# A change to a kernel

A Trainium2 kernel in raw Bass. Each change is traced through the code before it is run; then its result is given, and at the end why.

## The inputs

From the reference program:

~~~python
kernel_name = 'mk_early_fusion_d2_tok_img512_r4_1bf166'
~~~

The reference program's inputs, by name, type and shape:

~~~text
x: float32 [32, 3, 96, 96]
txt: float32 [32, 77, 128]
L0_tok_W_main: float32 [64, 768]
L0_tok_b_main: float32 [64]
L0_tok_W_sx: float32 [16, 768]
L0_tok_b_sx: float32 [16]
L0_tok_W_sy: float32 [16, 768]
L0_tok_b_sy: float32 [16]
L0_tok_ln_g: float32 [128]
L0_tok_ln_b: float32 [128]
L0_attn_qkv1_w: float32 [128, 384]
L0_attn_qkv2_w: float32 [128, 384]
L0_attn_proj_w: float32 [128, 128]
L0_attn_conv1_w: float32 [16, 6]
L0_attn_conv1_b: float32 [16]
L0_attn_conv2_w: float32 [4, 16]
L0_attn_conv2_b: float32 [4]
L0_attn_chain_logit: float32 []
L0_ffn_Wg: float32 [128, 8]
L0_ffn_W1: float32 [8, 128, 256]
L0_ffn_b1: float32 [8, 256]
L0_ffn_W2: float32 [8, 256, 128]
L0_ffn_b2: float32 [8, 128]
L1_attn_Wq: float32 [128, 128]
L1_attn_bq: float32 [128]
L1_attn_Wk: float32 [128, 128]
L1_attn_bk: float32 [128]
L1_attn_Wv: float32 [128, 128]
L1_attn_bv: float32 [128]
L1_attn_Wo: float32 [128, 128]
L1_attn_bo: float32 [128]
L1_attn_rel_k: float32 [137, 16]
L1_attn_rel_v: float32 [137, 16]
L1_ffn_router_w: float32 [128, 8]
L1_ffn_router_b: float32 [8]
L1_ffn_Wi: float32 [8, 128, 512]
L1_ffn_Wh: float32 [8, 128, 512]
L1_ffn_b: float32 [8, 512]
L1_ffn_Wo: float32 [8, 128, 128]
L1_ffn_bo: float32 [8, 128]
~~~

## The kernel

This version passes the check below. Parts that the changes do not touch are left out, as marked.

~~~python
from contextlib import ExitStack, contextmanager
import numpy as np
import concourse.bass as bass
from concourse import mybir
F32 = mybir.dt.float32
F16 = mybir.dt.float16
ALU = mybir.AluOpType
ACT = mybir.ActivationFunctionType
AX_X = mybir.AxisListType.X
B = 32
NT = 36
TX = 77
N = NT + TX
D = 128
# ... lines 15 to 19 left out
class Steps:
    def __init__(self, engine, sem, loop=0, per=0):
        self.engine, self.sem, self.base, self.per, self.n = engine, sem, loop * per, per, 0
    def done(self, instruction):
        instruction.then_inc(self.sem, 1)
        self.n += 1
        self.engine.wait_ge(self.sem, self.base + self.n)
    def close(self):
        assert self.n == self.per, (self.n, self.per)
class Phase:
# ... lines 30 to 37 left out
    def sb(self, name, shape, dtype=F32):
        return self.ctx.enter_context(self.nc.sbuf_tensor(f"{self.name}_{name}", shape, dtype))
    def sem(self, name):
        self.sems.append(self.nc.alloc_semaphore(f"{self.name}_{name}"))
        return self.sems[-1]
# ... lines 43 to 46 left out
def signal(engine, instruction, sem, count):
    instruction.then_inc(sem, 1)
    engine.wait_ge(sem, count)
def after(engine, sem, count):
    if count > 0:
        engine.wait_ge(sem, count)
def ln_tiles(ph, tag, parts):
    return {n: ph.sb(f"{tag}_{n}", [parts, B, 6] if n == "stats" else [parts, B])
            for n in ("stats", "sum", "diff", "var", "std", "rstd", "offset")}
def ln_variance(dve, steps, t, images, var_ready):
    st = t["stats"][:, images]
    dve.tensor_tensor(t["sum"][:, images], st[:, :, 1], st[:, :, 4], ALU.add).then_inc(steps.sem, 1)
    dve.tensor_tensor(t["diff"][:, images], st[:, :, 1], st[:, :, 4], ALU.subtract).then_inc(steps.sem, 1)
    steps.n += 2
    steps.done(dve.tensor_tensor(t["var"][:, images], st[:, :, 2], st[:, :, 5], ALU.add))
    steps.done(dve.scalar_tensor_tensor(t["diff"][:, images], t["diff"][:, images], D / 4.0, t["diff"][:, images], ALU.mult, ALU.mult))
    dve.tensor_tensor(t["var"][:, images], t["diff"][:, images], t["var"][:, images], ALU.add).then_inc(var_ready, 1)
def ln_scale(dve, steps, t, images, scale_ready):
# ... lines 65 to 78 stand in the diff
        with ph.block() as block:
            @block.vector
            def _(dve):
                steps = Steps(dve, s["dve_step"])
                def statistics(g, which):
                    for i in which:
                        dve.bn_stats(t["stats"][:, M * g + i, :], h[:, M * g + i, :]).then_inc(s["stats_done"], 1)
                def scale(g):
                    dve.wait_ge(s["std_ready"], g + 1)
                    ln_scale(dve, steps, t, images(g), s["scale_ready"])
                    dve.wait_ge(s["scale_ready"], g + 1)
                    for b in range(M * g + BY_ACT, M * g + M):
                        dve.tensor_scalar(hn[:, b, :], h[:, b, :], t["rstd"][:, b:b + 1], t["offset"][:, b:b + 1],
                                          ALU.mult, ALU.add).then_inc(s["by_dve"], 1)
                for g in range(G):
                    statistics(g, range(0, 3))
                    if g:
                        scale(g - 1)
                    statistics(g, range(3, M))
                    dve.wait_ge(s["stats_done"], M * (g + 1))
                    ln_variance(dve, steps, t, images(g), s["var_ready"])
# ... lines 100 to 105 stand in the diff
                        if i < BY_ACT:
                            pe.wait_ge(s["by_act"], BY_ACT * g + i + 1)
                        else:
                            pe.wait_ge(s["by_dve"], BY_DVE * g + i - BY_ACT + 1)
# ... lines 110 to 115 stand in the diff
                    act.wait_ge(s["var_ready"], g + 1)
                    act.activation(t["std"][:, images(g)], t["var"][:, images(g)], ACT.Sqrt, bias=eps[0:N], scale=1.0 / D)\
                       .then_inc(s["std_ready"], 1)
                root(0)
                for g in range(G):
                    act.wait_ge(s["scale_ready"], g + 1)
                    for b in range(M * g, M * g + BY_ACT):
                        act.activation(hn[:, b, :], h[:, b, :], ACT.Identity, bias=t["offset"][:, b:b + 1],
                                       scale=t["rstd"][:, b:b + 1]).then_inc(s["by_act"], 1)
                    if g + 1 < G:
                        root(g + 1)
                    for k in range(2 * g, 2 * g + 2):
                        act.wait_ge(s["turned"], k + 1)
                        act.activation(hT[:, 4 * k:4 * k + 4, :], ps[:, k, 0:4 * N].rearrange("p (b n) -> p b n", n=N),
                                       ACT.Copy).then_inc(s["moved"], 1)
                act.wait_ge(s["moved"], B // 4)
def front(nc, h, hT, ps, ident, eps, dram, next_loads, w_chain, next_in):
    CW, M, G, PARTS = 14, 8, B // 8, 4
    COLS = M * NT
    with Phase(nc, "front") as ph:
        sb = ph.sb
        xv, xh = sb("xv", [128, 3, B * 6, CW]), sb("xh", [128, 3, B, CW, 6])
        w_main, w_x, w_y = sb("w_main", [128, 2, 3, 64]), sb("w_x", [128, PARTS, 3, 32]), sb("w_y", [128, PARTS, 3, 32])
        bias, gain, shift = sb("bias", [D, 1]), sb("gain", [NT, D]), sb("shift", [NT, D])
# ... lines 140 to 146 stand in the diff
        txt_in = [ph.sem(f"txt_in{g}") for g in range(G)]
        def images(g):
            return slice(M * g, M * g + M)
        with ph.block() as block:
            @block.sync
            def _(sp):
                sp.dma_start(w_x[:], dram["tok_w_x"]).then_inc(s["weights_in"], 16)
                for g in range(G):
                    rows = slice(6 * M * g, 6 * M * (g + 1))
                    sp.dma_start(xv[:, :, rows, :], dram["x_v"][:, :, rows, :]).then_inc(x_in[g], 16)
                    if g == 0:
                        sp.dma_start(w_y[:], dram["tok_w_y"]).then_inc(s["weights_in"], 16)
# ... lines 159 to 167 stand in the diff
                sp.dma_start(w_chain[:], dram["la_chain"].partition_broadcast(N)).then_inc(next_in, 16)
            @block.tensor
            def _(pe):
                def embed(g, steps):
                    for i in steps:
# ... lines 173 to 183 left out
                    if last:
                        mm.then_inc(s["tokens_made"], 1)
                def turn_tokens(g):
                    pe.wait_ge(s["tokT_ready"], g + 1)
                    after(pe, s["tok_normed"], M * (g - 1))
                    for i in range(M):
                        tr = pe.transpose(ps[0:NT, 2 + 2 * (g % 2) + i // 4, i % 4 * D:(i % 4 + 1) * D],
                                          tokT[:, g % 2, i * NT:(i + 1) * NT], ident[:])
                    tr.then_inc(s["tok_turned"], 1)
                def turn_rows(g):
                    for half in range(2):
                        after(pe, s["hT_ready"], 2 * (g - 1) + half + 1)
                        for i in range(4 * half, 4 * half + 4):
# ... lines 197 to 203 stand in the diff
                    embed(g, range(0, 3))
# ... lines 205 to 215 stand in the diff
                    act.wait_ge(s["tokens_made"], g + 1)
                    after(act, s["tok_turned"], g - 1)
                    act.activation(tokT[:, g % 2], ps[:, g % 2, 0:COLS], ACT.Identity, bias=bias[:]).then_inc(s["tokT_ready"], 1)
                def root(g, t, parts, var, std):
                    act.wait_ge(s[var], g + 1)
                    act.activation(t["std"][:, images(g)], t["var"][:, images(g)], ACT.Sqrt, bias=eps[0:parts], scale=1.0 / D)\
                       .then_inc(s[std], 1)
                def norm_tokens(g):
                    act.wait_ge(s["tok_scale"], g + 1)
                    after(act, s["h_ready"], g - 1)
                    for i in range(M):
                        b = M * g + i
                        act.activation(tok[:, g % 2, i, :], ps[0:NT, 2 + 2 * (g % 2) + i // 4, i % 4 * D:(i % 4 + 1) * D], ACT.Identity,
                                       bias=tok_ln["offset"][:, b:b + 1], scale=tok_ln["rstd"][:, b:b + 1]).then_inc(s["tok_normed"], 1)
                def norm_rows(g):
                    act.wait_ge(s["row_scale"], g + 1)
                    after(act, s["row_turned"], 2 * (g - 1))
                    for i in range(M):
                        b = M * g + i
                        act.activation(hn[:, g % 2, i, :], h[:, b, :], ACT.Identity, bias=row_ln["offset"][:, b:b + 1],
                                       scale=row_ln["rstd"][:, b:b + 1]).then_inc(s["row_normed"], 1)
                def move_rows(g):
                    for half in range(2):
                        act.wait_ge(s["row_turned"], 2 * g + half + 1)
# ... lines 240 to 246 stand in the diff
                    norm_tokens(g)
                    if g + 1 < G:
                        move_tokens(g + 1)
                    if g:
                        root(g - 1, row_ln, N, "row_var", "row_std")
                        norm_rows(g - 1)
                        move_rows(g - 1)
                root(G - 1, row_ln, N, "row_var", "row_std")
                norm_rows(G - 1)
                move_rows(G - 1)
                act.wait_ge(s["hT_ready"], 2 * G)
            @block.vector
            def _(dve):
                tok_steps, row_steps = Steps(dve, s["tok_step"]), Steps(dve, s["row_step"])
                def tok_stats(g):
                    dve.wait_ge(s["tok_turned"], g + 1)
                    for i in range(M):
                        dve.bn_stats(tok_ln["stats"][:, M * g + i, :],
                                     ps[0:NT, 2 + 2 * (g % 2) + i // 4, i % 4 * D:(i % 4 + 1) * D]).then_inc(s["tok_stats"], 1)
                    dve.wait_ge(s["tok_stats"], M * (g + 1))
# ... lines 267 to 269 left out
                def gains(g):
                    dve.wait_ge(s["tok_normed"], M * (g + 1))
                    x = tok[:, g % 2]
                    dve.tensor_tensor(x, x, gain[:].unsqueeze(1).broadcast_to([NT, M, D]), ALU.mult).then_inc(s["gained"], 1)
                def shifts(g):
# ... lines 275 to 281 stand in the diff
                        ln_variance(dve, tok_steps, tok_ln, images(g), s["tok_var"])
                    if g:
                        dve.wait_ge(s["h_ready"], g)
                        dve.wait_ge(txt_in[g - 1], 16)
                        row_stats(g - 1, range(0, 3))
                    if g < G:
                        dve.wait_ge(s["tok_std"], g + 1)
                        ln_scale(dve, tok_steps, tok_ln, images(g), s["tok_scale"])
# ... lines 290 to 300 left out
def logic_attention(nc, h, hT, ps, ident, eps, dram):
    W = H * N
    R, G, C = 16, 7, 6
# ... lines 304 to 306 left out
    CA, CB, GA, X, Y = 0, 2, 4, 6, 7
    SCORED = (1, 3, 4, 6)
    maps = nc.dram_tensor("la_maps", (SAVED, N, C, W), F32, kind="Internal").ap()
    with Phase(nc, "la") as ph:
        sb = ph.sb
# ... lines 312 to 323 left out
        consts_in = ph.sem("consts_in")
# ... lines 325 to 332 left out
        gate = sb("gate", [N, 4, W])
        diff, soft = sb("diff", [N, W]), sb("soft", [N, W])
        mix, ET = sb("mix", [N, 2, W]), sb("ET", [N, W])
        T, ych, yT = sb("T", [N, D]), sb("ych", [128, 4, N]), sb("yT", [128, N])
# ... lines 337 to 343 left out
        s = {n: ph.sem(n) for n in names}
        ring = [ph.sem(f"ring{i}") for i in range(RING)]
        left_in = [ph.sem(f"left_in{i}") for i in range(2)]
        S_saved, ln_saved = ([ph.sem(f"{n}{i}") for i in range(2)] for n in ("S_saved", "ln_saved"))
        gates_in = [ph.sem(f"gates_in{i}") for i in range(2)]
# ... lines 349 to 367 left out
        with ph.block() as block:
# ... lines 369 to 431 left out
            def _(pool):
                pool.memset(left[:], 0.0).then_inc(s["zeroed"], 1)
                for p in PERIODS:
# ... lines 435 to 440 left out
                    if ok(c):
                        after(pool, s["soft_ready"], c)
                        pool.tensor_tensor(diff[:], S[:, c % 4, 1], S[:, c % 4, 0], ALU.subtract).then_inc(s["diff_ready"], 1)
# ... lines 444 to 446 left out
                    if ok(z):
                        for i in range(2):
# ... lines 449 to 451 left out
                            pool.tensor_tensor(by_head(P[:, z % 2, i]), by_head(S[:, z % 4, i]), per_head(top[:, i]),
                                               ALU.subtract).then_inc(s["shifted"], 1)
# ... lines 454 to 458 left out
            def _(pe):
# ... lines 460 to 516 left out
                def values(f):
                    pe.wait_ge(s["S_out"], 2 * min(f + 2, B))
                    pe.matmul(ps[0:N, X, 0:2 * D], hT[:, f, :], w_v[:], start=True, stop=True).then_inc(s["V_made"], 1)
# ... lines 520 to 545 left out
                def chain(b):
                    pe.wait_ge(s["T_ready"], b + 1)
                    attend(X, T[:], PT[:, 0]).then_inc(s["chain_made"], 1)
# ... lines 549 to 563 left out
                pe.wait_ge(consts_in, ALL_IN)
# ... lines 565 to 597 left out
            def _(act):
# ... lines 599 to 624 left out
                def raise_scores(z):
                    act.wait_ge(s["shifted"], 2 * z + 2)
# ... lines 627 to 631 left out
                def softplus(c):
                    act.wait_ge(s["abs_raised"], c + 1)
                    act.activation(soft[:], soft[:], ACT.Ln, bias=one[0:N]).then_inc(s["soft_logged"], 1)
                def log_product(f, i):
# ... lines 636 to 639 left out
                    act.activation(two(to), banks((CB, CA)[i]), ACT.Ln, bias=tiny[0:N]).then_inc(s["ln_ready"], 1)
                act.wait_ge(consts_in, ALL_IN)
# ... lines 642 to 671 left out
            def _(dve):
# ... lines 673 to 687 left out
                def straight_scores(z, i):
# ... lines 689 to 695 left out
                    dve.tensor_reduce(top[:, i], by_head(x), AX_X, ALU.max).then_inc(s["top_ready"], 1)
                def mixing(m, i):
                    A = mix[:, m % 2]
                    S1, S2, chain = S[:, m % 4, 0], S[:, m % 4, 1], Cr[:, m % 3]
                    if i == 1:
# ... lines 701 to 703 left out
                        done = dve.scalar_tensor_tensor(A, gate[:, 2], -0.5, gate[:, 0], ALU.mult, ALU.add)
                    elif i == 2:
                        dve.wait_ge(s["soft_ready"], m + 1)
                        done = dve.scalar_tensor_tensor(soft[:], gate[:, 1], 1.0, soft[:], ALU.add, ALU.mult)
                    elif i == 3:
                        done = dve.scalar_tensor_tensor(chain, gate[:, 3], 1.0, chain, ALU.add, ALU.mult)
                    elif i == 4:
                        dve.wait_ge(s["mix_step"], 5 * m + 3)
                        done = dve.scalar_tensor_tensor(A, A, 0.5, S2, ALU.add, ALU.mult)
                    elif i == 5:
                        dve.wait_ge(s["mix_step"], 5 * m + 4)
                        done = dve.scalar_tensor_tensor(A, S1, 2.0, A, ALU.mult, ALU.add)
                    done.then_inc(s["mix_step"], 1)
# ... lines 717 to 719 left out
                def mix_sum(m):
                    A = mix[:, m % 2]
# ... lines 722 to 724 left out
                    dve.tensor_reduce(mix_top[:], by_head(A), AX_X, ALU.max).then_inc(s["mix_top_step"], 1)
                def mix_shift(m):
                    A = by_head(mix[:, m % 2])
                    dve.wait_ge(s["mix_top_step"], 2 * m + 2)
                    dve.tensor_tensor(A, A, per_head(mix_top[:]), ALU.subtract).then_inc(s["mixed"], 1)
# ... lines 730 to 750 left out
                def transported(f):
                    dve.wait_ge(s["T_made"], f + 1)
                    after(dve, s["chain_made"], f)
                    dve.tensor_scalar(T[:], ps[0:N, X, 0:D], w_chain[:], None, ALU.mult).then_inc(s["T_ready"], 1)
# ... lines 755 to 774 left out
                dve.wait_ge(consts_in, ALL_IN)
# ... lines 776 to 816 left out
def expert_choice(nc, h, hT, ps, ident, eps, dram):
    E, F, TOP, PLACES = 8, 256, 2 * N // 8, 32
    HALF, Q = B // 2, 4
    GROUPS = HALF // Q
    with Phase(nc, "ec") as ph:
        sb = ph.sb
        hn = sb("hn", [N, B, D])
        w_gate = sb("w_gate", [D, E])
# ... lines 825 to 841 stand in the diff
        left, best = sb("left", [128, 2, N]), sb("best", [128, 2, 4, 8])
        above, equal, rank = sb("above", [128, 2, N]), sb("equal", [128, 2, N]), sb("rank", [128, 2, N])
        room, ones = sb("room", [128, 2]), sb("ones", [128, N])
        hot, weighted = sb("hot", [N, 2, E, Q, PLACES]), sb("weighted", [N, 2, E, Q, PLACES])
        chosen_x = sb("chosen_x", [D, 2, E, HALF, PLACES])
# ... lines 847 to 853 stand in the diff
        def images(q):
            return slice(Q * q, Q * q + Q)
        with ph.block() as block:
            @block.tensor
            def _(pe):
                def gather(q):
                    pe.wait_ge(s["hot_ready"], q + 1)
                    after(pe, s["chosen_x_ready"], q)
                    for i in range(Q):
                        mm = pe.matmul(ps[:, i // 2, i % 2 * 256:(i % 2 + 1) * 256], hn[:, Q * q + i, :], hot[:, q % 2, :, i, :],
                                       start=True, stop=True)
                    mm.then_inc(s["gathered"], 1)
                def turn(q):
                    pe.wait_ge(s["weighted_ready"], q + 1)
                    after(pe, s["back_ready"], q)
                    for e in range(E):
                        tr = pe.transpose(ps[:, 2 + e // HB, e % HB * N:(e % HB + 1) * N],
                                          weighted[:, q % 2, e].rearrange("p i s -> p (i s)"), ident[0:N, 0:N])
                    tr.then_inc(s["turned"], 1)
# ... lines 873 to 888 left out
                def put_back(q):
# ... lines 890 to 894 left out
                    after(pe, s["added"], q if q < 5 else q - 1)
                    for e in range(E):
                        for i in range(Q):
                            rows_of = slice(32 * i, 32 * i + 32)
# ... lines 899 to 908 stand in the diff
                                      ident[0:N, 0:N])
                tr.then_inc(s["rows_made"], 1)
                for k in range(2):
                    pe.wait_ge(s["chosen"], k + 1)
                    pe.transpose(ps[0:N, 6 + k, 0:128], rank[:, k, :], ident[:]).then_inc(s["turned_back"], 1)
                pe.wait_ge(s["place_ready"], 2)
# ... lines 915 to 930 left out
            def _(act):
# ... lines 932 to 936 left out
                def raise_hidden(n):
                    for c in range(2):
                        act.wait_ge(s["hid_made"], 2 * n + c + 1)
                        after(act, s["out_made"], n - 1)
                        act.activation(hid[:, n % 2, c, :, 0:TOP], ps[:, 4 + c, 0:HALF * TOP].rearrange("p (i s) -> p i s", s=TOP),
                                       ACT.Gelu, bias=b1[:, n % E, c:c + 1]).then_inc(s["hid_ready"], 1)
                act.wait_ge(s["shifted"], 1)
                act.activation(gate[:], gate[:], ACT.Exp).then_inc(s["raised"], 1)
# ... lines 945 to 952 left out
            def _(dve):
                steps = Steps(dve, s["dve_step"])
                def one_hot(q):
# ... lines 956 to 959 left out
                    signal(dve, dve.tensor_tensor(x, place[:, images(q), :].rearrange("p i e -> p e i").unsqueeze(3).broadcast_to(shape),
                                                  place_no[:].unsqueeze(1).unsqueeze(1).broadcast_to(shape), ALU.is_equal),
                           s["hot_ready"], q + 1)
                    after(dve, s["turned"], q - 1)
                    dve.tensor_tensor(weighted[:, q % 2], x, gate[:, images(q), :].rearrange("p i e -> p e i").unsqueeze(3).broadcast_to(shape),
                                      ALU.mult).then_inc(s["weighted_ready"], 1)
                def take_back(q):
                    dve.wait_ge(s["turned"], q + 1)
                    dve.tensor_copy(back[:, q].rearrange("p (k e) n -> p k (e n)", k=2), ps[:, 2:4, 0:HB * N]).then_inc(s["back_ready"], 1)
                def take_result(n):
                    k, e = n // E, n % E
                    dve.wait_ge(s["out_made"], n + 1)
                    dve.tensor_tensor(result[:, GROUPS * k:GROUPS * (k + 1), e, :], ps[:, 6 + n % 2, :].rearrange("p (g d) -> p g d", d=D),
                                      b2[:, e, :].unsqueeze(1).broadcast_to([128, GROUPS, D]), ALU.add).then_inc(s["out_ready"], 1)
                def add(q):
                    bank = 4 if q in (5, 7) else 0
                    dve.wait_ge(s["put_back"], q + 1)
                    part = h[:, images(q), :]
# ... lines 978 to 987 stand in the diff
                signal(dve, dve.tensor_tensor(gate[:], gate[:], inv[:].unsqueeze(2).broadcast_to(wide), ALU.mult), s["gate_ready"], 1)
                dve.wait_ge(s["rows_made"], 1)
                steps.done(dve.tensor_copy(rows[:], ps[:, 1, 0:2 * N].rearrange("p (k n) -> p k n", k=2)))
                steps.done(dve.tensor_copy(left[:], rows[:]))
                for k in range(2):
                    for r in range(TOP // 8):
                        steps.done(dve.max(best[:, k, r, :], left[:, k, :]))
                        steps.done(dve.match_replace(left[:, k, :], best[:, k, r, :], left[:, k, :], -1.0))
                    steps.done(dve.max(best[:, k, TOP // 8, :], left[:, k, :]))
                    last = best[:, k, TOP // 8, TOP % 8 - 1:TOP % 8]
                    steps.done(dve.tensor_scalar(above[:, k, :], rows[:, k, :], last, None, ALU.is_gt))
                    steps.done(dve.tensor_scalar(equal[:, k, :], rows[:, k, :], last, None, ALU.is_equal))
                    steps.done(dve.tensor_reduce(room[:, k:k + 1], above[:, k, :], AX_X, ALU.add))
                    steps.done(dve.tensor_scalar(room[:, k:k + 1], room[:, k:k + 1], -1.0, float(TOP), ALU.mult, ALU.add))
                    steps.done(dve.tensor_tensor_scan(rank[:, k, :], ones[:], equal[:, k, :], 0.0, ALU.mult, ALU.add))
                    steps.done(dve.scalar_tensor_tensor(equal[:, k, :], rank[:, k, :], room[:, k:k + 1], equal[:, k, :],
                                                        ALU.is_le, ALU.mult))
                    steps.done(dve.tensor_tensor(above[:, k, :], above[:, k, :], equal[:, k, :], ALU.add))
                    steps.done(dve.tensor_tensor_scan(rank[:, k, :], ones[:], above[:, k, :], 0.0, ALU.mult, ALU.add))
                    dve.tensor_tensor(rank[:, k, :], rank[:, k, :], above[:, k, :], ALU.mult).then_inc(s["chosen"], 1)
                for k in range(2):
                    dve.wait_ge(s["turned_back"], k + 1)
# ... lines 1010 to 1027 left out
def relative_attention(nc, h, hT, ps, ident, dram):
    J = 2 * N - 1
    W = H * N
# ... lines 1031 to 1036 left out
    with Phase(nc, "ra") as ph:
        sb = ph.sb
# ... lines 1039 to 1059 left out
        s = {n: ph.sem(n) for n in names}
# ... lines 1061 to 1066 left out
        def by_bank(x):
# ... lines 1068 to 1070 left out
        with ph.block() as block:
            @block.sync
            def _(sp):
                for tile, name in loads:
                    sp.dma_start(tile[:], dram[name]).then_inc(s["consts_in"], 16)
                for tile, name in rows:
                    sp.dma_start(tile[:], dram[name].partition_broadcast(N)).then_inc(s["consts_in"], 16)
                sp.wait_ge(s["scores_made"], B)
# ... lines 1079 to 1082 left out
            def _(pool):
                pool.wait_ge(s["consts_in"], ALL_IN)
                pool.tensor_tensor(h[:], h[:], b_out[:].unsqueeze(1).broadcast_to([N, B, D]), ALU.add).then_inc(s["bias_added"], 1)
                for b in range(B):
                    pool.wait_ge(s["inv_ready"], b + 1)
                    zb = by_head(z[:, b % 4])
                    pool.tensor_tensor(zb, zb, inv[:, b % 2].unsqueeze(2).broadcast_to([N, H, N]), ALU.mult).then_inc(s["normed"], 1)
            @block.tensor
            def _(pe):
# ... lines 1092 to 1111 left out
                def scores(b):
                    if b >= 1:
                        pe.wait_ge(s["shifted"], b)
# ... lines 1115 to 1123 left out
                    mm.then_inc(s["scores_made"], 1)
                def turn(b):
# ... lines 1126 to 1131 left out
                    tr.then_inc(s["turned"], 1)
# ... lines 1133 to 1174 left out
                pe.wait_ge(s["consts_in"], ALL_IN)
# ... lines 1176 to 1217 left out
            def _(act):
                act.wait_ge(s["consts_in"], ALL_IN)
# ... lines 1220 to 1229 left out
                for b in range(B + 2):
                    if b < B:
                        act.wait_ge(s["shifted"], b + 1)
                        act.activation(z[:, b % 4], z[:, b % 4], ACT.Exp).then_inc(s["raised"], 1)
                    if b >= 2:
                        act.wait_ge(s["turned"], b - 1)
# ... lines 1236 to 1252 left out
            def _(dve):
                def largest(b):
                    dve.wait_ge(s["scores_made"], b + 1)
                    x = ps[0:N, 0:4, 0:2 * N].rearrange("p j (t n) -> p j t n", t=2)
                    signal(dve, dve.tensor_reduce(top[:, b % 2].rearrange("p (j t) -> p j t", t=2), x, AX_X, ALU.max), s["top_step"], b + 1)
                    if b >= 4:
                        dve.wait_ge(s["turned"], b - 3)
                    for j in (0,):
                        dve.tensor_tensor(z[:, b % 4].rearrange("p (j t n) -> p j t n", j=4, t=2), x,
                                          top[:, b % 2].rearrange("p (j t) -> p j t", t=2).unsqueeze(3).broadcast_to([N, 4, 2, N]),
                                          ALU.subtract).then_inc(s["shifted"], 1)
                def sums(b):
                    dve.wait_ge(s["raised"], b + 1)
# ... lines 1266 to 1284 left out
                dve.wait_ge(s["consts_in"], ALL_IN)
                dve.tensor_scalar(q_bias[:], q_scale[:], b_q[:], None, ALU.mult).then_inc(s["bias_set"], 1)
                for c in range(B // Q4):
# ... lines 1288 to 1290 left out
                    dve.tensor_tensor(V[:, Q4 * c:Q4 * c + Q4, :], ps[0:N, bank + 2, :].rearrange("p (b d) -> p b d", d=D),
                                      b_v[:].unsqueeze(1).broadcast_to([N, Q4, D]), ALU.add).then_inc(s["kv_ready"], 1)
# ... lines 1293 to 1318 left out
def lstm_experts(nc, h, hT, ps, ident, eps, dram, out):
    E, K, T = 8, 2, B
# ... lines 1321 to 1323 left out
    PASSES = ((0, 0), (0, 1), (1, 0))
    m_dram = nc.dram_tensor("ls_masks", (T * E * K, NP), F16, kind="Internal").ap()
    w_dram = nc.dram_tensor("ls_weights", (T * E * K, N), F32, kind="Internal").ap()
    halves = (slice(0, N - 1), slice(N - 1, N))
# ... lines 1328 to 1341 stand in the diff
        mask, wmask = sb("mask", [N, T, E, K]), sb("wmask", [N, T, E, K])
        turned_m, turned_w = sb("turned_m", [128, 4, NP], F16), sb("turned_w", [128, 4, N])
        bias = sb("bias", [D, E, 4])
        w_out, b_out = sb("w_out", [D, E, D]), sb("b_out", [E * K, D])
# ... lines 1346 to 1348 left out
        hT_parts = sb("hT_parts", [D, T, 2, NP], F16)
        xm = sb("xm", [D, 2, E, K, 2, NP], F16)
        gates = sb("gates", [D, 2, 3, 2 * C])
        cells = sb("cells", [D, P, 2, 2 * C])
        prod = sb("prod", [D, 2, 2 * C])
# ... lines 1354 to 1360 stand in the diff
        s = {n: ph.sem(n) for n in names}
        choices_in, weights_in = ([s[f"{n}_in{k}"] for k in range(2)] for n in ("choices", "weights"))
        wide = [N, T, E]
# ... lines 1364 to 1372 stand in the diff
                    sp.wait_ge(s["turned_ready"], i + 1)
                    sp.dma_start(rows.rearrange("(k p) n -> p k n", p=128), turned[:]).then_inc(s["turned_stored"], 16)
                def masks(t):
                    k = t % 2
                    if t >= 2:
                        sp.wait_ge(s["xm_ready"], P * (t - 1))
                    sp.dma_start(m_all[:, k].rearrange("p e k n -> p (e k n)"),
                                 m_dram[t * E * K:(t + 1) * E * K, :].rearrange("r n -> (r n)").partition_broadcast(D)
                                 ).then_inc(choices_in[k], 16)
                def weights(t):
# ... lines 1383 to 1387 left out
                    sp.dma_start(w_all[:, k].rearrange("p e c -> p (e c)"),
                                 w_dram[rows, :].rearrange("r n -> (r n)").partition_broadcast(D)).then_inc(weights_in[k], 16)
                    sp.dma_start(w_row[:, k], w_dram[rows, :]).then_inc(weights_in[k], 16)
# ... lines 1391 to 1394 left out
                sp.wait_ge(s["turned_stored"], 32)
# ... lines 1396 to 1400 left out
                for t in range(2, T):
                    if t + 1 < T:
# ... lines 1403 to 1405 left out
                result(T - 2)
                result(T - 1)
                sp.wait_ge(s["rows_out"], 32 * T)
            @block.tensor
            def _(pe):
                def outputs(t):
                    pe.wait_ge(s["hc_ready"], P * (t + 1))
                    if t:
                        pe.wait_ge(s["y_added"], t)
# ... lines 1415 to 1424 stand in the diff
                        tr = pe.transpose(ps[:, i, k * N:(k + 1) * N], m[:, 8 * k:8 * k + 8].rearrange("p t e k -> p (t e k)"),
                                          ident[0:N, 0:N])
                    tr.then_inc(s["turned_made"], 1)
                pe.wait_ge(s["turned_ready"], 2)
                pe.wait_ge(s["w_in_low"], 1)
                for t in range(T):
                    for e in range(E):
# ... lines 1432 to 1450 left out
                        if e == 3 and t:
                            if t == 1:
                                pe.wait_ge(s["consts_in"], 48)
                                pe.wait_ge(weights_in[0], 32)
# ... lines 1455 to 1457 left out
            def _(act):
                def turn(i, dst):
                    act.wait_ge(s["turned_made"], i + 1)
                    act.activation(dst, ps[:, i, 0:4 * N].rearrange("p (k n) -> p k n", k=4), ACT.Copy).then_inc(s["turned_ready"], 1)
                def gate(n, j):
# ... lines 1463 to 1476 left out
                act.activation(by_part[:, 0, :, 0:N], hT[:], ACT.Copy).then_inc(s["hT_high"], 1)
                act.wait_ge(w_in_loaded, 16)
                act.activation(w_in_parts[:, 0], w_in[:], ACT.Copy).then_inc(s["w_in_high"], 1)
                act.wait_ge(w_rec_loaded, 16)
                act.activation(w_rec_parts[:, 0], w_rec[:], ACT.Copy).then_inc(s["w_rec_high"], 1)
                act.wait_ge(s["gap_ready"], 1)
                act.activation(ratio[:], ratio[:], ACT.Exp).then_inc(s["ratio_ready"], 1)
# ... lines 1484 to 1486 left out
                act.wait_ge(s["consts_in"], 48)
# ... lines 1488 to 1505 left out
            def _(dve):
                steps = Steps(dve, s["dve_step"])
# ... lines 1508 to 1524 left out
                def weigh(q):
                    t, p = q // P, q % P
                    dve.wait_ge(weights_in[t % 2], 32 * (t // 2 + 1))
# ... lines 1528 to 1532 left out
                def low_part(q):
# ... lines 1534 to 1536 left out
                    dve.tensor_tensor(pair[1], state[:], pair[0], ALU.subtract).then_inc(s["low_ready"], 1)
# ... lines 1538 to 1551 left out
                    dve.tensor_tensor(cells[:, p, 1], prod[:, 0], prod[:, 1], ALU.add).then_inc(s["cell_ready"], 1)
                def add_outputs(t):
                    dve.wait_ge(s["y_made"], t + 1)
                    dve.tensor_tensor(h[:, t, :], ps[0:N, 7, 0:D], h[:, t, :], ALU.add).then_inc(s["y_added"], 1)
                signal(dve, dve.memset(turned_m[:, :, N:NP], 0.0), s["zero_set"], 1)
# ... lines 1557 to 1566 stand in the diff
                    steps.done(dve.tensor_tensor(pick[:], logit[:], best[:, k, :].unsqueeze(2).broadcast_to(wide), ALU.is_equal))
                    steps.done(dve.tensor_tensor(pick[:], pick[:], order[:].unsqueeze(1).broadcast_to(wide), ALU.mult))
                    steps.done(dve.tensor_reduce(late[:], pick[:], AX_X, ALU.max))
                    picked = dve.tensor_tensor(chosen, pick[:], late[:].unsqueeze(2).broadcast_to(wide), ALU.is_equal)
                    if k == 1:
                        signal(dve, picked, s["masks_ready"], 1)
                    else:
                        steps.done(picked)
                        steps.done(dve.tensor_scalar(pick[:], chosen, -1e38, None, ALU.mult))
                        steps.done(dve.tensor_tensor(logit[:], logit[:], pick[:], ALU.add))
                signal(dve, dve.tensor_tensor(ratio[:], best[:, 1, :], best[:, 0, :], ALU.subtract), s["gap_ready"], 1)
                dve.wait_ge(s["hT_high"], 1)
                signal(dve, dve.tensor_tensor(by_part[:, 1, :, 0:N], hT[:], by_part[:, 0, :, 0:N], ALU.subtract), s["hT_low"], 1)
                dve.wait_ge(s["ratio_ready"], 1)
                steps.done(dve.tensor_scalar(late[:], ratio[:], 1.0, None, ALU.add))
                steps.done(dve.reciprocal(weight[:, 0, :], late[:]))
                steps.done(dve.tensor_tensor(weight[:, 1, :], ratio[:], weight[:, 0, :], ALU.mult))
                for k in range(K):
                    w = dve.tensor_tensor(wmask[:, :, :, k], mask[:, :, :, k], weight[:, k, :].unsqueeze(2).broadcast_to(wide), ALU.mult)
                    if k == 1:
                        w.then_inc(s["masks_ready"], 1)
                dve.wait_ge(s["w_in_high"], 1)
                dve.tensor_tensor(w_in_parts[:, 1], w_in[:], w_in_parts[:, 0], ALU.subtract).then_inc(s["w_in_low"], 1)
# ... lines 1590 to 1592 left out
                dve.tensor_tensor(w_rec_parts[:, 1], w_rec[:], w_rec_parts[:, 0], ALU.subtract).then_inc(s["w_rec_low"], 1)
# ... lines 1594 to 1611 left out
def build(nc, dram, out):
    with ExitStack() as ctx:
        def sb(name, shape):
            return ctx.enter_context(nc.sbuf_tensor(name, shape, F32))
        h = sb("h", [N, B, D])
        hT = sb("hT", [D, B, N])
        ident = sb("ident", [128, 128])
        eps = sb("eps", [128, 1])
        ps = ctx.enter_context(nc.psum_tensor("ps", [128, 8, BANK], F32))
        const_in = ctx.enter_context(nc.semaphore("const_in"))
        eps_set = ctx.enter_context(nc.semaphore("eps_set"))
        with nc.Block() as block:
            @block.sync
            def _(sp):
                sp.dma_start(ident[:], dram["ident"]).then_inc(const_in, 16)
                sp.wait_ge(const_in, 16)
            @block.vector
            def _(dve):
                dve.memset(eps[:], LN_EPS).then_inc(eps_set, 1)
# ... lines 1631 to 1636 left out
def host_layout(a):
# ... lines 1638 to 1707 left out
    gate = [0, 1, 3, 2]
# ... lines 1709 to 1719 left out
    dram = {k: nc.dram_tensor("in_" + k, v.shape, F32, kind="ExternalInput").ap() for k, v in arrays.items()}
# ... lines 1721 to 1724 left out
~~~

## The check

Each version is built for the chip and then run in the instruction-level simulator with its race detector on. The run must end, and the outputs must be finite and agree with the reference within bounds. A version can fail by a data race, a semaphore race, a deadlock, NaN or inf, wrong values, a read of memory that it has not written, or a refusal by the build. The simulator fills memory that was never written with NaN and refuses most reads of bytes that still belong to an earlier tile. The race detector takes semaphore waits and drains, with what follows from them, as order. Queue order serves between TensorE's matmuls and transposes, except in the row-tile case below; on another engine it does not order a compute instruction's write after an earlier compute instruction's read, whatever the distance. It also counts as data races, when nothing orders them, two engines on one PSUM bank and 32-partition quadrant, reads included; two matmuls from different row tiles of one tiling mode into one bank and quadrant; and two Pool instructions in which different Q7 cores both read or both write the same 16 partitions, the cores being counted from each operand's start partition. A wait on an engine's compute instruction covers its earlier compute instructions. Most reads of SBUF or PSUM bytes last written under another tensor's name are refused, padding included.

## Change 1, to the kernel above

~~~diff
--- before.py
+++ after.py
@@ -65,14 +65,16 @@
     steps.done(dve.reciprocal(t["rstd"][:, images], t["std"][:, images]))
     dve.scalar_tensor_tensor(t["offset"][:, images], t["sum"][:, images], -0.5, t["rstd"][:, images], ALU.mult, ALU.mult)\
        .then_inc(scale_ready, 1)
-def norm_and_turn(nc, name, h, hT, ps, ident, eps, hn=None):
+def scores_of(ps):
+    return ps[0:N, :, 4 * N:4 * N + 32].rearrange("p k (i e) -> p k i e", e=8)
+def norm_and_turn(nc, name, h, hT, ps, ident, eps, hn=None, gate=None, gate_in=None, gate_count=0):
     M, G, BY_ACT = 8, B // 8, 6
     BY_DVE = M - BY_ACT
     with Phase(nc, name) as ph:
         if hn is None:
             hn = ph.sb("hn", [N, B, D])
         t = ln_tiles(ph, "ln", N)
-        names = "stats_done var_ready std_ready scale_ready dve_step by_act by_dve turned moved".split()
+        names = "stats_done var_ready std_ready scale_ready dve_step by_act by_dve turned moved gated".split()
         s = {n: ph.sem(n) for n in names}
         def images(g):
             return slice(M * g, M * g + M)
@@ -100,6 +102,17 @@
                 scale(G - 1)
             @block.tensor
             def _(pe):
+                def gate_products(g):
+                    if g == 0:
+                        pe.wait_ge(gate_in, gate_count)
+                    for k in range(2 * g, 2 * g + 2):
+                        pe.wait_ge(s["moved"], k + 1)
+                        for i in range(4):
+                            mm = pe.matmul(ps[0:N, k, 4 * N + 8 * i:4 * N + 8 * i + 8], hT[:, 4 * k + i, :], gate[:],
+                                           start=True, stop=True)
+                    mm.then_inc(s["gated"], 1)
+                    if g == G - 1:
+                        pe.wait_ge(s["gated"], G)
                 for g in range(G):
                     for i in range(M):
                         b = M * g + i
@@ -110,6 +123,10 @@
                         tr = pe.transpose(ps[:, b // 4, (b % 4) * N:(b % 4 + 1) * N], hn[:, b, :], ident[0:N, 0:N])
                         if b % 4 == 3:
                             tr.then_inc(s["turned"], 1)
+                    if gate is not None and g:
+                        gate_products(g - 1)
+                if gate is not None:
+                    gate_products(G - 1)
             @block.scalar
             def _(act):
                 def root(g):
@@ -140,7 +157,7 @@
         tokT, tok = sb("tokT", [D, 2, COLS]), sb("tok", [NT, 2, M, D])
         hn = sb("hn", [N, 2, M, D])
         tok_ln, row_ln = ln_tiles(ph, "tok", NT), ln_tiles(ph, "row", N)
-        names = ("weights_in tokens_made tokT_ready tok_turned tok_stats tok_var tok_std tok_scale tok_normed gained h_ready "
+        names = ("weights_in small_in tokens_made tokT_ready tok_turned tok_stats tok_var tok_std tok_scale tok_normed gained h_ready "
                  "row_stats row_var row_std row_scale row_normed row_turned hT_ready tok_step row_step").split()
         s = {n: ph.sem(n) for n in names}
         x_in = [ph.sem(f"x_in{g}") for g in range(G)]
@@ -159,9 +176,9 @@
                         sp.dma_start(w_main[:], dram["tok_w_main"]).then_inc(s["weights_in"], 16)
                     sp.dma_start(xh[:, :, images(g)], dram["x_h"][:, :, images(g)]).then_inc(x_in[g], 16)
                     if g == 0:
-                        sp.dma_start(bias[:], dram["tok_bias"]).then_inc(s["weights_in"], 16)
-                        sp.dma_start(gain[:], dram["tok_gain"].partition_broadcast(NT)).then_inc(s["weights_in"], 16)
-                        sp.dma_start(shift[:], dram["tok_shift"].partition_broadcast(NT)).then_inc(s["weights_in"], 16)
+                        sp.dma_start(bias[:], dram["tok_bias"]).then_inc(s["small_in"], 16)
+                        sp.dma_start(gain[:], dram["tok_gain"].partition_broadcast(NT)).then_inc(s["small_in"], 16)
+                        sp.dma_start(shift[:], dram["tok_shift"].partition_broadcast(NT)).then_inc(s["small_in"], 16)
                     sp.dma_start(h[NT:N, images(g), :], dram["txt"][images(g)].rearrange("b t d -> t b d")).then_inc(txt_in[g], 16)
                 for tile, name in next_loads:
                     sp.dma_start(tile[:], dram[name]).then_inc(next_in, 16)
@@ -197,7 +214,7 @@
                             pe.wait_ge(s["row_normed"], M * g + i + 1)
                             tr = pe.transpose(ps[:, 6 + half, i % 4 * N:(i % 4 + 1) * N], hn[:, g % 2, i, :], ident[0:N, 0:N])
                         tr.then_inc(s["row_turned"], 1)
-                pe.wait_ge(s["weights_in"], 96)
+                pe.wait_ge(s["weights_in"], 48)
                 for g in range(G):
                     pe.wait_ge(x_in[g], 32)
                     after(pe, s["tokT_ready"], g - 1)
@@ -205,11 +222,9 @@
                     if g:
                         turn_tokens(g - 1)
                     embed(g, range(3, 12))
-                    if g >= 2:
-                        turn_rows(g - 2)
                 turn_tokens(G - 1)
-                turn_rows(G - 2)
-                turn_rows(G - 1)
+                for g in range(G):
+                    turn_rows(g)
             @block.scalar
             def _(act):
                 def move_tokens(g):
@@ -240,7 +255,8 @@
                         b = M * g + 4 * half
                         act.activation(hT[:, b:b + 4, :], ps[:, 6 + half, 0:4 * N].rearrange("p (b n) -> p b n", n=N),
                                        ACT.Copy).then_inc(s["hT_ready"], 1)
-                act.wait_ge(s["weights_in"], 96)
+                act.preload_act_table_set("sqrt_and_others")
+                act.wait_ge(s["small_in"], 48)
                 move_tokens(0)
                 for g in range(G):
                     root(g, tok_ln, NT, "tok_var", "tok_std")
@@ -275,7 +291,7 @@
                     dve.wait_ge(s["gained"], g + 1)
                     dve.tensor_tensor(h[0:NT, images(g), :], tok[:, g % 2], shift[:].unsqueeze(1).broadcast_to([NT, M, D]),
                                       ALU.add).then_inc(s["h_ready"], 1)
-                dve.wait_ge(s["weights_in"], 96)
+                dve.wait_ge(s["small_in"], 48)
                 for g in range(G + 1):
                     if g < G:
                         tok_stats(g)
@@ -825,17 +841,17 @@
         w1, b1 = sb("w1", [D, E, F]), sb("b1", [128, E, 2])
         w2, b2 = sb("w2", [128, E, 2, D]), sb("b2", [128, E, D])
         place_no = sb("place_no", [N, PLACES])
-        consts_in = ph.sem("consts_in")
+        consts_in, gate_in = ph.sem("consts_in"), ph.sem("gate_in")
         with ph.block() as block:
             @block.sync
             def _(sp):
-                sp.dma_start(w_gate[:], dram["ec_w_gate"]).then_inc(consts_in, 16)
+                sp.dma_start(w_gate[:], dram["ec_w_gate"]).then_inc(gate_in, 16)
                 sp.dma_start(place_no[:], dram["ec_place_no"].partition_broadcast(N)).then_inc(consts_in, 16)
                 sp.dma_start(b1[:], dram["ec_b1"]).then_inc(consts_in, 16)
                 sp.dma_start(w1[:], dram["ec_w1"]).then_inc(consts_in, 16)
                 sp.dma_start(w2[:], dram["ec_w2"]).then_inc(consts_in, 16)
                 sp.dma_start(b2[:].rearrange("p e d -> p (e d)"), dram["ec_b2"].partition_broadcast(128)).then_inc(consts_in, 16)
-        norm_and_turn(nc, "ec_norm", h, hT, ps, ident, eps, hn)
+        norm_and_turn(nc, "ec_norm", h, hT, ps, ident, eps, hn, w_gate, gate_in, 16)
         gate, place = sb("gate", [N, B, E]), sb("place", [N, B, E])
         peak, total, inv = sb("peak", [N, B]), sb("total", [N, B]), sb("inv", [N, B])
         rows = sb("rows", [128, 2, N])
@@ -847,7 +863,7 @@
         back = sb("back", [128, 2 * GROUPS, E, N])
         hid = sb("hid", [128, 2, 2, HALF, PLACES])
         result = sb("result", [128, 2 * GROUPS, E, D])
-        names = ("scores_made shifted raised gate_ready rows_made chosen turned_back place_ready hot_ready weighted_ready "
+        names = ("shifted raised gate_ready rows_made chosen turned_back place_ready hot_ready weighted_ready "
                  "gathered chosen_x_ready turned back_ready hid_zero hid_made hid_ready out_made out_ready put_back added dve_step").split()
         s = {n: ph.sem(n) for n in names}
         wide = [N, B, E]
@@ -899,10 +915,7 @@
                             mm = pe.matmul(ps[0:N, bank + i, 0:D], back[rows_of, q, e, :], result[rows_of, q, e, :],
                                            start=(e == 0), stop=(e == E - 1))
                     mm.then_inc(s["put_back"], 1)
-                pe.wait_ge(consts_in, 96)
-                for b in range(B):
-                    mm = pe.matmul(ps[0:N, 0, b * E:(b + 1) * E], hT[:, b, :], w_gate[:], start=True, stop=True)
-                mm.then_inc(s["scores_made"], 1)
+                pe.wait_ge(consts_in, 80)
                 pe.wait_ge(s["gate_ready"], 1)
                 for k in range(2):
                     tr = pe.transpose(ps[:, 1, k * N:(k + 1) * N], gate[:, k * HALF:(k + 1) * HALF, :].rearrange("p b e -> p (b e)"),
@@ -978,10 +991,10 @@
                     dve.tensor_tensor(part, ps[0:N, bank:bank + Q, 0:D], part, ALU.add).then_inc(s["added"], 1)
                 steps.done(dve.memset(ones[:], 1.0))
                 dve.memset(hid[:], 0.0).then_inc(s["hid_zero"], 1)
-                dve.wait_ge(s["scores_made"], 1)
-                scores = ps[0:N, 0, 0:B * E].rearrange("p (b e) -> p b e", e=E)
-                steps.done(dve.tensor_reduce(peak[:], scores, AX_X, ALU.max))
-                dve.tensor_tensor(gate[:], scores, peak[:].unsqueeze(2).broadcast_to(wide), ALU.subtract).then_inc(s["shifted"], 1)
+                scores, by_bank = scores_of(ps), peak[:].rearrange("p (k i) -> p k i", i=4)
+                steps.done(dve.tensor_reduce(by_bank, scores, AX_X, ALU.max))
+                dve.tensor_tensor(gate[:].rearrange("p (k i) e -> p k i e", i=4), scores,
+                                  by_bank.unsqueeze(3).broadcast_to([N, B // 4, 4, E]), ALU.subtract).then_inc(s["shifted"], 1)
                 dve.wait_ge(s["raised"], 1)
                 steps.done(dve.tensor_reduce(total[:], gate[:], AX_X, ALU.add))
                 steps.done(dve.reciprocal(inv[:], total[:]))
@@ -1328,14 +1341,17 @@
     with Phase(nc, "ls") as ph:
         sb = ph.sb
         w_in, w_rec = sb("w_in", [D, E, 4, D]), sb("w_rec", [D, E, 4, D])
-        w_in_loaded, w_rec_loaded = ph.sem("w_in_loaded"), ph.sem("w_rec_loaded")
+        w_route, b_route, order = sb("w_route", [D, E]), sb("b_route", [N, E]), sb("order", [N, E])
+        w_in_loaded, w_rec_loaded, route_in = ph.sem("w_in_loaded"), ph.sem("w_rec_loaded"), ph.sem("route_in")
         with ph.block() as block:
             @block.sync
             def _(sp):
+                sp.dma_start(w_route[:], dram["ls_w_route"]).then_inc(route_in, 16)
+                sp.dma_start(b_route[:], dram["ls_b_route"].partition_broadcast(N)).then_inc(route_in, 16)
+                sp.dma_start(order[:], dram["ls_order"].partition_broadcast(N)).then_inc(route_in, 16)
                 sp.dma_start(w_in[:], dram["ls_w_in"]).then_inc(w_in_loaded, 16)
                 sp.dma_start(w_rec[:], dram["ls_w_rec"]).then_inc(w_rec_loaded, 16)
-        norm_and_turn(nc, "ls_norm", h, hT, ps, ident, eps)
-        w_route, b_route, order = sb("w_route", [D, E]), sb("b_route", [N, E]), sb("order", [N, E])
+        norm_and_turn(nc, "ls_norm", h, hT, ps, ident, eps, gate=w_route, gate_in=route_in, gate_count=48)
         logit, pick = sb("logit", [N, T, E]), sb("pick", [N, T, E])
         best, late = sb("best", [N, K, T]), sb("late", [N, T])
         ratio, weight = sb("ratio", [N, T]), sb("weight", [N, K, T])
@@ -1354,7 +1370,7 @@
         tc, state = sb("tc", [D, 2 * C]), sb("state", [D, 2 * C])
         state_parts = sb("state_parts", [D, 2, E, C], F16)
         wh, hc = sb("wh", [D, 2, K, N]), sb("hc", [D, E, N])
-        names = ("route_in consts_in logits_made gap_ready ratio_ready masks_ready turned_made turned_ready turned_stored "
+        names = ("consts_in gap_ready ratio_ready masks_ready turned_made turned_ready turned_stored "
                  "hT_high hT_low w_in_high w_in_low w_rec_high w_rec_low choices_in0 choices_in1 weights_in0 weights_in1 "
                  "zero_set xm_ready gates_made gates_ready products_ready cell_ready tc_ready state_ready high_ready low_ready "
                  "wh_ready hc_ready y_made y_added rows_out dve_step").split()
@@ -1364,9 +1380,6 @@
         with ph.block() as block:
             @block.sync
             def _(sp):
-                sp.dma_start(w_route[:], dram["ls_w_route"]).then_inc(s["route_in"], 16)
-                sp.dma_start(b_route[:], dram["ls_b_route"].partition_broadcast(N)).then_inc(s["route_in"], 16)
-                sp.dma_start(order[:], dram["ls_order"].partition_broadcast(N)).then_inc(s["route_in"], 16)
                 for tile, name in ((bias, "ls_bias"), (w_out, "ls_w_out"), (b_out, "ls_b_out")):
                     sp.dma_start(tile[:], dram[name]).then_inc(s["consts_in"], 16)
                 for i, (rows, turned) in enumerate(((m_dram, turned_m), (w_dram, turned_w))):
@@ -1415,10 +1428,6 @@
                     for e in range(E):
                         pe.matmul(ps[0:N, 7, 0:D], hc[:, e], w_out[:, e, :], start=(e == 0), stop=False)
                     pe.matmul(ps[0:N, 7, 0:D], w_row[:, t % 2], b_out[:], start=False, stop=True).then_inc(s["y_made"], 1)
-                pe.wait_ge(s["route_in"], 48)
-                for b in range(T):
-                    mm = pe.matmul(ps[0:N, 6, b * E:(b + 1) * E], hT[:, b, :], w_route[:], start=True, stop=True)
-                mm.then_inc(s["logits_made"], 1)
                 for i, m in enumerate((mask, wmask)):
                     pe.wait_ge(s["masks_ready"], i + 1)
                     for k in range(4):
@@ -1557,10 +1566,9 @@
                 signal(dve, dve.memset(hT_parts[:, :, :, N:NP], 0.0), s["zero_set"], 2)
                 signal(dve, dve.memset(cells[:], 0.0), s["zero_set"], 3)
                 by_part = hT_parts[:].rearrange("p t i n -> p i t n")
-                dve.wait_ge(s["route_in"], 48)
-                dve.wait_ge(s["logits_made"], 1)
-                steps.done(dve.tensor_tensor(logit[:], ps[0:N, 6, 0:T * E].rearrange("p (t e) -> p t e", e=E),
-                                             b_route[:].unsqueeze(1).broadcast_to(wide), ALU.add))
+                dve.wait_ge(route_in, 48)
+                steps.done(dve.tensor_tensor(logit[:].rearrange("p (k i) e -> p k i e", i=4), scores_of(ps),
+                                             b_route[:].unsqueeze(1).unsqueeze(1).broadcast_to([N, T // 4, 4, E]), ALU.add))
                 for k in range(K):
                     chosen = mask[:, :, :, k]
                     steps.done(dve.tensor_reduce(best[:, k, :], logit[:], AX_X, ALU.max))
~~~

### Trace

1. The hunks, in order.
- `scores_of(ps)`: a view of columns 452 to 483 of all 8 banks. `norm_and_turn` gains `gate`, `gate_in`, `gate_count` and a semaphore `gated`.
- `gate_products(g)` on TensorE: 8 matmuls per group into banks 2g and 2g+1. It is called for g-1 after group g's transposes and once for G-1 at the end.
- front: a new semaphore `small_in` takes the three DMAs of `bias`, `gain` and `shift`.
- front, TensorE: the `weights_in` wait goes from 96 to 48. `turn_rows(g - 2)` leaves the loop, and all `turn_rows` calls now follow `turn_tokens(G - 1)`.
- front, ScalarE: a table preload, then `small_in` 48. VectorE: `small_in` 48.
- ec: `w_gate` moves to `gate_in`, `consts_in` drops to 80, and the score matmuls and `scores_made` go. VectorE reads `scores_of(ps)`.
- ls: route tiles and DMAs move before the norm, the logit matmuls and `logits_made` go, and the logit add reads `scores_of(ps)`.

2. Gate products, bounds and banks. N = 113, so 4N = 452 and the last column is 452 + 32 - 1 = 483, within 512. Group 0 waits `moved` 1 and 2, and then writes banks 0 and 1. Could ScalarE still read these banks? The `moved` increments sit on the ScalarE copies that read `ps[:, k, 0:4 * N]`, so those reads are complete. Group 3 waits `moved` 7 and 8 for banks 6 and 7. Each matmul has `start=True` and is a complete product in its own columns, so cleared written bits harm nothing. The transposed data in the bank has been copied out already.

3. Does `gate_products` wait on something behind itself? In trip g=1, `gate_products(0)` waits `moved` 2. ScalarE reaches it after `turned` 1 and 2, signalled by group 0's transposes. ScalarE calls `root(1)` before moving group 0, and that needs `var_ready` 2. VectorE reaches `ln_variance` of group 1 after `scale(0)`, which needs only `std_ready` 1. No TensorE step is involved, so this closes.

4. Readers after the norm. TensorE ends with `pe.wait_ge(s["gated"], G)`, so all products are complete within that block, before the next block's VectorE reads. In ec the next TensorE write to bank 1 waits `gate_ready` 1, which follows both score reads. In ls the first transposes into `ps[:, i, ...]` wait `masks_ready`, which follows the logit add.

5. Operand shapes. `scores_of(ps)` is [113, 8, 4, 8]; the reduce output `by_bank` is [113, 8, 4]; the subtraction takes a broadcast to [113, 8, 4, 8]. The logit add has T // 4 = 8, the same shape. Each has one PSUM input at most, and three free dimensions, as the printed `one_hot` operands have. Legal.

6. DMA counts. `weights_in` now has `w_x`, `w_y` and `w_main`: 3 × 16 = 48. `small_in` has three: 48. In ec, `consts_in` keeps `place_no`, `b1`, `w1`, `w2`, `b2`: 5 × 16 = 80. `route_in` has 3 × 16 = 48. TensorE uses `gate` after `gate_in`, and VectorE waits `route_in` 48 before `b_route` and `order`. Each count is the full sum, so partial completions cannot satisfy it, as the Trainium skill's page "DMA: Bandwidth & Descriptors" requires of a wait.

7. front, the reordered `turn_rows`. G = 32 // 8 = 4. Question: does ScalarE need a row transpose before it produces what TensorE needs to get that far? ScalarE's program:
- before the loop: `move_tokens(0)`, so `tokT_ready` = 1.
- g=0: `norm_tokens(0)`, `move_tokens(1)`, so `tokT_ready` = 2.
- g=1: `norm_tokens(1)`, `move_tokens(2)`, so `tokT_ready` = 3; then `root(0, row_ln, ...)`, `norm_rows(0)`, `move_rows(0)`.
- g=2: `norm_tokens(2)`, `move_tokens(3)`, so `tokT_ready` = 4.

`move_rows(0)` begins with `act.wait_ge(s["row_turned"], 2 * g + half + 1)`, that is `row_turned` >= 1. Only `tr.then_inc(s["row_turned"], 1)` in `turn_rows` increments it.

8. TensorE's program now:
- g=0: `embed(0)`.
- g=1: `after(pe, s["tokT_ready"], 0)` is empty; `turn_tokens(0)` waits `tokT_ready` 1.
- g=2: `tokT_ready` 1; `turn_tokens(1)` waits 2.
- g=3: `tokT_ready` 2; `turn_tokens(2)` waits 3, which ScalarE supplies in its g=1 trip before `move_rows(0)`. `embed(3)` finishes and `tokens_made` = 4.
- then `turn_tokens(3)`: `pe.wait_ge(s["tokT_ready"], 4)`.

The fourth `tokT_ready` comes from `move_tokens(3)` in ScalarE's trip g=2, behind `move_rows(0)` of trip g=1. `move_rows(0)` waits `row_turned` 1, and `turn_rows(0)` stands after `turn_tokens(3)` on TensorE. TensorE waits on ScalarE and ScalarE on TensorE. A wait in an engine's stream blocks everything after it there, so neither can move.

9. Does any other line break the cycle? `tokT_ready` is incremented only in `move_tokens`, and `row_turned` only in `turn_rows`. The scalar loop and its tail are printed whole in the kernel above, and the diff leaves their order unchanged. In the earlier version `turn_rows(0)` stood in TensorE's trip g=2, whose waits reach only `tokT_ready` 2, supplied in ScalarE's g=0. That trip served `move_rows(0)` before `turn_tokens(3)`. The removed `if g >= 2: turn_rows(g - 2)` carried that service.

10. Do earlier steps fail before the stall? Until then, embed(2) overwrites bank 0 after `tokT_ready` 1, and the token banks 2 to 5 are guarded by `tok_normed`: `turn_tokens(2)` waits `tok_normed` 8. ScalarE gives 8 in trip g=0. `bias` is read after `small_in` 48, and `gain` and `shift` likewise. No race appears. Space in ls: `w_route`, `b_route` and `order` add 96 bytes per partition while the norm is live, beside 32 KiB of weights and a 16 KiB `hn`. `preload_act_table_set` is a builder call whose rules the Trainium skill does not state; the set name `sqrt_and_others` is one it lists.

11. Weighing. The cycle between `turn_tokens(3)` and `move_rows(0)` holds on every schedule and lies in the front phase, before any of the gate changes run. The count and shape changes close. The forecast is a hang, with a small remainder for a refusal of the table preload at build.

Verdict before the run: it deadlocks (chance of passing: 2 in 100).

### Result

The version deadlocked.

~~~text
DeadlockException: Deadlock detected!
simulate(): machine quiescent with 20 timeline(s) still parked — deadlock:
  core 0 I-287: parked on SemWait { wait: SyncWait { sync_type: semaphore, id: 106, ant_name: Some("front_tokT_ready"), wait_mode: sem_ge_imm, wait_value: Some(4), wait_reg: None }, receive_overhead_ns: 12 }
  core 0 I-411: parked on SemWait { wait: SyncWait { sync_type: semaphore, id: 120, ant_name: Some("front_row_turned"), wait_mode: sem_ge_imm, wait_value: Some(1), wait_reg: None }, receive_overhead_ns: 8 }
  core 0 I-587: parked on SemWait { wait: SyncWait { sync_type: semaphore, id: 110, ant_name: Some("front_tok_std"), wait_mode: sem_ge_imm, wait_value: Some(3), wait_reg: None }, receive_overhead_ns: 7 }
[cut]
~~~

## Trying a fix

Steps 7 and 8 found it. I-287, `front_tokT_ready` at 4, is TensorE in `turn_tokens(3)`; I-411, `front_row_turned` at 1, is ScalarE in `move_rows(0)`; I-587, `front_tok_std` at 3, is VectorE behind ScalarE. The rest is cut. `turn_rows(0)` must precede `turn_tokens(3)`.

~~~diff
--- before.py
+++ after.py
@@ -223,6 +223,7 @@
                         turn_tokens(g - 1)
                     embed(g, range(3, 12))
+                turn_rows(0)
                 turn_tokens(G - 1)
-                for g in range(G):
+                for g in range(1, G):
                     turn_rows(g)
             @block.scalar
~~~

`turn_rows(0)` now needs only `row_normed` 8, issued before `move_rows(0)`. ScalarE then reaches `move_tokens(3)` before `move_rows(1)`, so `turn_tokens(3)` gets `tokT_ready` 4, and `turn_rows(1)` follows. All embeds stay ahead of the row turns. Counts and banks are unchanged. The build, with its table preload, was accepted, since the simulation ran. The remaining risk is a fault in the gate products or score views, hidden so far by the hang. Chance of passing: 88 in 100.

The patched version passed the check.

The run confirms the cure: the build accepts it and the check finds no hang or race. It was not run on a chip. "must precede" is too strong: with TensorE's order kept, moving `move_rows(0)` behind `move_tokens(3)` on ScalarE would by the code also open the cycle. The patch gives up one part of the change: `turn_rows(0)` no longer follows the last `turn_tokens`. All embeds still precede the row turns.

## Why change 1 failed

The code decides the case: each engine's stream stops at an unmet `wait_ge`, and each missing increment stood behind such a wait on the other engine. Before the change, `turn_rows(g - 2)` inside TensorE's loop ran `turn_rows(0)` ahead of `turn_tokens(3)`, so the cycle did not close. A chip would hang too: the Trainium skill's page "Debugging Trainium Hangs" lists an unsatisfiable set of semaphore waits as a cause.

The trace in hindsight. Steps 7 and 8 decided it, and they hold: both waits of their cycle appear in the message.

Step 10 left the `preload_act_table_set` call open. The failing version reached the simulator, so the build had accepted it. The failing run stopped in front, before the gate products of steps 2 to 5. The patched version keeps them and passed, so the check found no fault there.

To carry over. When work is moved later in one engine's stream, list the semaphores it increments and find where each other engine waits for them. Then check that no increment needed by the steps now ahead of it stands behind such a wait, directly or through a third engine.
